# A change to a kernel

A Trainium2 kernel in raw Bass. Each change is traced through the code before it is run; then its result is given, and at the end why.

## The inputs

From the reference program:

~~~python
kernel_name = 'mk_metaformer_d1_conv_nchw128_r2_7d71d3'
_drawn_inputs = setup_inputs
def setup_inputs(seed: int=0):
    np.random.seed(seed)
    _w = jnp.asarray
    def _rec_inputs():
        import jax
        import jax.numpy as jnp
        _gk = jax.random.key(seed)
        x = 7.22e-05 + 1 * jax.random.normal(jax.random.fold_in(_gk, 1), (16, 64, 32, 32), jnp.float32)
        return x
    x = _rec_inputs()
    def _L0_conv_setup():
        import jax, jax.numpy as jnp
        import numpy as np
        from jax import lax
        def _conv2d_nchw(x, w, pad_h):
            return lax.conv_general_dilated(x, w, window_strides=(1, 1), padding=((pad_h, pad_h), (0, 0)), dimension_numbers=('NCHW', 'OIHW', 'NCHW'))
        key = jax.random.key(seed)
        ks = jax.random.split(key, 7)
        B, C, S, W = (16, 64, 32, 32)
        NH = 64
        return {'image': jax.random.normal(ks[0], (B, C, S, W), dtype=jnp.float32), 'w_itos': jax.random.normal(ks[1], (4 * NH, C, 3, 1), dtype=jnp.float32) * 0.05, 'b_itos': jax.random.normal(ks[2], (4 * NH,), dtype=jnp.float32) * 0.05, 'w_stos': jax.random.normal(ks[3], (4 * NH, NH, 3, 1), dtype=jnp.float32) * 0.05, 'b_stos': jax.random.normal(ks[4], (4 * NH,), dtype=jnp.float32) * 0.05, 'h0': jax.random.normal(ks[5], (NH, W, 1), dtype=jnp.float32), 'c0': jax.random.normal(ks[6], (NH, W, 1), dtype=jnp.float32)}
    _L0_conv_all = _L0_conv_setup()
    _L0_conv_in = {k: v for k, v in _L0_conv_all.items() if k in ('w_itos', 'b_itos', 'w_stos', 'b_stos', 'h0', 'c0')}
    del _L0_conv_all
    def _L0_ffn_setup():
        import jax, jax.numpy as jnp
        import numpy as np
        B, S, D, E, H, O, K = (256, 1024, 64, 32, 256, 64, 8)
        key = jax.random.key(seed)
        k0, k1, k2, k3 = jax.random.split(key, 4)
        x = jax.random.normal(k0, (B, S, D), dtype=jnp.float32)
        gate_w = jax.random.normal(k1, (E, D), dtype=jnp.float32) * (1.0 / np.sqrt(D))
        gate_b = jnp.zeros((E,), dtype=jnp.float32)
        weight1 = jax.random.uniform(k2, (E, D + 1, H), dtype=jnp.float32, minval=-1.0, maxval=1.0) * (1.0 / np.sqrt(D + 1))
        weight2 = jax.random.uniform(k3, (E, H + 1, O), dtype=jnp.float32, minval=-1.0, maxval=1.0) * (1.0 / np.sqrt(H + 1))
        return {'x': x, 'gate_w': gate_w, 'gate_b': gate_b, 'weight1': weight1, 'weight2': weight2}
    _L0_ffn_all = _L0_ffn_setup()
    _L0_ffn_in = {k: v for k, v in _L0_ffn_all.items() if k in ('gate_w', 'gate_b', 'weight1', 'weight2')}
    del _L0_ffn_all
    return {'x': x, 'L0_conv_w_itos': _L0_conv_in['w_itos'], 'L0_conv_b_itos': _L0_conv_in['b_itos'], 'L0_conv_w_stos': _L0_conv_in['w_stos'], 'L0_conv_b_stos': _L0_conv_in['b_stos'], 'L0_conv_h0': _L0_conv_in['h0'], 'L0_conv_c0': _L0_conv_in['c0'], 'L0_ffn_gate_w': _L0_ffn_in['gate_w'], 'L0_ffn_gate_b': _L0_ffn_in['gate_b'], 'L0_ffn_weight1': _L0_ffn_in['weight1'], 'L0_ffn_weight2': _L0_ffn_in['weight2']}
def setup_inputs(seed=0):
    import zlib
    import numpy as np
    out = dict(_drawn_inputs(seed))
    spreads = {'L0_ffn_gate_b': (0.0, 0.1)}
    factors = {'L0_conv_b_stos': 3.137,
     'L0_ffn_gate_w': 8.0,
     'L0_ffn_weight1': 8.0,
     'L0_ffn_weight2': 8.0}
    for name, (base, spread) in spreads.items():
        noise = np.random.default_rng([zlib.crc32(name.encode()), seed]).standard_normal(out[name].shape)
        drawn = base * np.exp(spread * noise) if base else spread * noise
        out[name] = jnp.asarray(drawn.astype(out[name].dtype))
    for name, factor in factors.items():
        out[name] = (out[name] * factor).astype(out[name].dtype)
    return out
~~~

## The kernel

This version passes the check below. Parts that the changes do not touch are left out, as marked.

~~~python
from contextlib import ExitStack
import concourse.bass as bass
from concourse import mybir
F32 = mybir.dt.float32
F16 = mybir.dt.float16
ACT = mybir.ActivationFunctionType
ALU = mybir.AluOpType
AX = mybir.AxisListType
B, C, S, W = 16, 64, 32, 32
E, K, H = 32, 8, 256
NB = B // 2
HALF_E = E // 2
COLS = NB * W
RT = 4
TOK = RT * W
NT = S // RT
NG = NB // 2
QUAD = 4
GATES = 4 * C
LAST = S - 1
GATE_ORDER = (3, 2, 0, 1)
O, F, I, G = range(4)
# ... lines 23 to 25 left out
N_TAPS = len(W_TAPS)
# ... lines 27 to 32 left out
DMA = 16
FIRST_PARTS = slice(0, 256), slice(256, 512), slice(512, 1024)
LOAD_STEPS = (1, 2), (1, 2), (1, 2), (1, 2), (1, 2), (1, 2), (0, 1, 2, 3), (0, 1, 2)
LAST_R = slice(0, 4), slice(4, 8), slice(8, 16)
# ... lines 37 to 40 left out
def half(h):
    return slice(C * h, C * h + C)
# ... lines 43 to 45 left out
def metaformer(nc, x, w_itos, b_itos, w_stos, b_stos, h0, c0, gate_w, gate_b, w1, w2, out, scratch0, scratch1):
    ctx = ExitStack()
    with ctx:
        def sb(name, shape, dt=F32):
            return ctx.enter_context(nc.sbuf_tensor(name, shape, dt))
        def sem(name):
            return ctx.enter_context(nc.semaphore(name))
        ident = sb("ident", [128, 128])
# ... lines 54 to 57 left out
        c_first = sb("c_first", [128, W])
        w_stack = sb("w_stack", [128, 2, N_TAPS, 128])
        w_hi = sb("w_hi", [128, N_TAPS, GATES], F16)
        w_lo = sb("w_lo", [128, N_TAPS, GATES], F16)
        b_rows = sb("b_rows", [4, 2, 2 * C])
        bias = sb("bias", [128, 4])
        gw_rows = sb("gw_rows", [2 * E, 2 * C])
        gw_mean = sb("gw_mean", [2 * E, 1])
        gw = sb("gw", [128, 2 * E])
        gbias = sb("gbias", [128, 1])
# ... lines 68 to 77 stand in the diff
        r0 = sb("r0", [128, 2, B])
        r0t = sb("r0t", [B, 2, TOK])
        rb_xr = sb("rb_xr", [128, 2, NB * TOK])
        rb = rb_xr[:, 0, :].rearrange("p (b t) -> p b t", b=NB)
        xr = rb_xr[:, 1, :].rearrange("p (s b w) -> p s b w", s=RT, b=NB)
        x_split = sb("x_split", [128, 2, 2, RT * COLS], F16)
        x_hi, x_lo = ([x_split[:, p, m, :].rearrange("p (s c) -> p s c", s=RT) for p in range(2)] for m in range(2))
        h_hi = [sb(f"h_hi{p}", [128, NB, PAD], F16) for p in range(2)]
        h_lo = [sb(f"h_lo{p}", [128, NB, PAD], F16) for p in range(2)]
        sg_i = sb("sg_i", [128, COLS])
        h32 = sb("h32", [128, 2, COLS])
        cell = sb("cell", [128, 2, COLS])
        fc = sb("fc", [128, COLS])
        xtok = sb("xtok", [128, NT, B, C])
        st1 = sb("st1", [128, B, BN])
        v1 = sb("v1", [128, 4, B])
        r1 = sb("r1", [128, 2, B])
        r1t = sb("r1t", [B, TOK])
        rbf = sb("rbf", [128, NG, TOK])
        lgr = sb("lgr", [128, 2, NG, TOK])
        lg = sb("lg", [128, NG, NT, TOK])
        cands = sb("cands", [128, NG, 2 * K])
        top = sb("top", [128, NG, K])
        top_e = sb("top_e", [128, NG, K])
        gb_max = sb("gb_max", [128, NG])
        gb_sub = sb("gb_sub", [128, NG])
        esum = sb("esum", [128, NG])
        rsum = sb("rsum", [128, NG])
        pooled = sb("pooled", [128, NG, C])
        pmean = sb("pmean", [128, NG])
        tail_room = sb("tail_room", [128, NG * NT * TOK])
        exps = [tail_room[:, NT * TOK * g:NT * TOK * g + NT * TOK] for g in range(NG)]
# ... lines 110 to 121 stand in the diff
        ps_t = psum[4:6]
        ps_lg, ps_r, ps_ig = psum[6], psum[6], psum[7][:, 0:COLS]
        W_BANKS, W_READY = (0, 0, 1, 2, 2), (2, 2, 3, 5, 5)
        PICK_BANKS = psum[4:6] + psum[0:2]
# ... lines 126 to 140 stand in the diff
        s_gate_centered = sem("s_gate_centered")
        s_gate_turned = sem("s_gate_turned")
        s_gate_kept = sem("s_gate_kept")
        s_raw_logits = sem("s_raw_logits")
        s_rsum = sem("s_rsum")
        s_w_sum = sem("s_w_sum")
        s_w_mean = sem("s_w_mean")
        s_x_weights = sem("s_x_weights")
        s_w_turned = sem("s_w_turned")
# ... lines 150 to 198 left out
        s_scaled_logits = sem("s_scaled_logits")
        s_last_logits = sem("s_last_logits")
        s_last_h = sem("s_last_h")
        s_last_x1 = sem("s_last_x1")
        s_gelu_table = sem("s_gelu_table")
        s_exp_table = sem("s_exp_table")
        s_early = sem("s_early")
        s_top = sem("s_top")
        s_sub = sem("s_sub")
# ... lines 208 to 214 stand in the diff
        s_picks_kept = sem("s_picks_kept")
        s_pooled = sem("s_pooled")
        s_centered = sem("s_centered")
        s_pooled_turned = sem("s_pooled_turned")
# ... lines 219 to 234 stand in the diff
        block = ctx.enter_context(nc.Block())
        @block.sync
        def _(q):
            def load_x(u, halves):
                for h in halves:
                    q.dma_start(xc[half(h), :, u, :], x_cm[h, :, :, u * TOK:u * TOK + TOK]).then_inc(s_x[u], DMA)
            def load_experts(n):
                m = n // 2
                some = slice(E // 8 * m, E // 8 * m + E // 8)
                if n % 2 == 0:
                    q.dma_start(w1s[half(m // 2 % 2), E // 4 * (m // 4) + E // 8 * (m % 2):][:, 0:E // 8, :],
                                w1[some, 0:C, :].rearrange("e c h -> c e h")).then_inc(s_expert_w_in, DMA)
                else:
                    q.dma_start(w2s[:, some, :, :], w2[some, 0:H, :].rearrange("e (j k) o -> j e k o", k=2)) \
                        .then_inc(s_expert_w_in, DMA)
            def spread_r0(u):
# ... lines 251 to 254 left out
                for h in range(2):
                    q.dma_start(rb[half(h), :, :], scratch0[u % 2].rearrange("(b h) t -> h b t", h=2)[h]
                                .partition_broadcast(C)).then_inc(s_rb_in, DMA)
            def spread_r1(u):
                q.wait_ge(s_r1_kept, u + 1)
                wait(q, s_rbf_in, QUAD * DMA * u)
# ... lines 261 to 263 left out
                r_g = scratch1.rearrange("(g q) t -> q g t", q=QUAD)
                for k in range(QUAD):
                    q.dma_start(rbf[E * k:E * k + E, :, :], r_g[k].partition_broadcast(E)).then_inc(s_rbf_in, DMA)
# ... lines 267 to 271 left out
            for h in range(2):
                q.dma_start(h_first[half(h), :], h0.rearrange("c w one -> c (w one)")).then_inc(s_init_in, DMA)
                q.dma_start(c_first[half(h), :], c0.rearrange("c w one -> c (w one)")).then_inc(s_init_in, DMA)
            for h in range(2):
                for n, b in enumerate((b_itos, b_stos)):
                    q.dma_start(b_rows[:, n, half(h)], b.rearrange("(g c) -> g c", c=C)).then_inc(s_bias_in, DMA)
            load_x(2, (0, 1))
            q.wait_ge(s_gate_zeroed, 1)
            for h in range(2):
# ... lines 281 to 289 stand in the diff
            for t in range(NT):
                if t > 1:
                    spread_r1(t - 2)
                for i in LOAD_STEPS[t]:
                    q.wait_ge(s_h32, RT * t + i + 1)
                    if t < 4:
                        load_x(4 + t, (i - LOAD_STEPS[t][0],))
                    else:
                        load_experts(piece)
# ... lines 299 to 304 stand in the diff
            for n, part in enumerate(FIRST_PARTS):
                q.wait_ge(s_y_sum, n + 1)
                q.dma_start(out_cm[0, :, 0, part], ys[0][half(0), part]).then_inc(s_out[0], DMA)
            for b in range(1, NB):
                q.wait_ge(s_y_sum, 2 * b + 3)
                q.dma_start(out_cm[0, :, b, :], ys[b][half(0), :]).then_inc(s_out[0], DMA)
            for h in range(2):
                q.wait_ge(s_out[h], (NB + 2) * DMA)
        @block.gpsimd
        def _(p):
            p.memset(gw_rows[:, :], 0.0).then_inc(s_gate_zeroed, 1)
            p.memset(ident[:, :], 0.0).then_inc(s_const, 1)
            p.wait_ge(s_const, 1)
            p.affine_select(out=ident[:, :], in_=ident[:, :], compare_op=ALU.not_equal, fill=1.0,
# ... lines 319 to 325 left out
            def residual(t, i):
# ... lines 327 to 329 left out
                p.tensor_tensor(here, here, h32[:, i % 2, :].rearrange("p (b w) -> p b w", w=W), ALU.add) \
                    .then_inc(s_x1, 1)
            def scale_rows(u, k):
                p.wait_ge(s_rb_in, 2 * DMA * u)
                p.wait_ge(s_x_lo, 2 * u + k - 1)
                toks = slice(2 * W * k, 2 * W * k + 2 * W)
                p.tensor_tensor(xr[:, 2 * k:2 * k + 2, :, :], xc[:, :, u, toks].rearrange("p b (s w) -> p s b w", w=W),
                                rb[:, :, toks].rearrange("p b (s w) -> p s b w", w=W), ALU.mult).then_inc(s_xr, 1)
            def lo_of_x(u, k):
                p.wait_ge(s_x_hi, 2 * u + k + 1)
                rows = slice(2 * k, 2 * k + 2)
                p.tensor_tensor(x_lo[u % 2][:, rows, :], xr[:, rows, :, :].rearrange("p s b w -> p s (b w)"),
                                x_hi[u % 2][:, rows, :], ALU.subtract).then_inc(s_x_lo, 1)
# ... lines 343 to 353 left out
            def scale_tokens(u, k):
                p.wait_ge(s_r1, u + 1)
                p.wait_ge(s_xtok, 2 * u + 2)
                here = xtok[:, u, 8 * k:8 * k + 8, :]
                p.tensor_tensor(here, here, r1[:, u % 2, 8 * k:8 * k + 8].unsqueeze(2).to_broadcast([128, 8, C]),
                                ALU.mult).then_inc(s_xtok_scaled, 1)
            p.wait_ge(s_const, 3)
            for k in range(2):
                p.wait_ge(s_x_var, 4 * k + 4)
                part = slice(8 * k, 8 * k + 8)
                p.tensor_tensor(r0[:, 0, part], v0[:, 3, part], pow_exp[:, part], ALU.pow).then_inc(s_r0, 1)
            p.wait_ge(s_bias_in, 4 * DMA)
            p.tensor_tensor(b_rows[:, 0, :], b_rows[:, 0, :], b_rows[:, 1, :], ALU.add).then_inc(s_bias_sum, 1)
            p.wait_ge(s_bias_sum, 1)
            p.wait_ge(s_init_in, 4 * DMA)
            p.tensor_copy(cell[:, 0, :].rearrange("p (b w) -> p b w", w=W),
                          c_first[:, :].unsqueeze(1).to_broadcast([128, NB, W])).then_inc(s_first_cell, 1)
            p.wait_ge(s_h_hi, 1)
            p.tensor_tensor(h_lo[0][:, :, 1:W + 1], h_first[:, :].unsqueeze(1).to_broadcast([128, NB, W]),
# ... lines 373 to 375 left out
            for t in range(NT):
# ... lines 377 to 393 left out
                    residual(t, 2)
                    if t + 1 < NT:
                        lo_of_x(t + 1, 0)
                if t > 0:
                    rsqrt1(t - 1)
                if t + 1 < NT:
                    residual(t, 3)
                    lo_of_x(t + 1, 1)
                if t > 0:
# ... lines 403 to 409 stand in the diff
            for k in range(2):
                p.wait_ge(s_r1, NT + 1 + k)
                scale_tokens(NT - 1, k)
            p.wait_ge(s_marked, 2)
            tokens = lg[:, 1, :, :].rearrange("p t k -> p (t k)")
            p.tensor_tensor(tokens, tokens, exps[1], ALU.subtract).then_inc(s_pick[1], 1)
        @block.scalar
        def _(a):
            def hi_of_x0():
                for k in range(2):
                    a.wait_ge(s_x0_turned, k + 1)
                    a.activation(x_hi[0][:, :, 4 * W * k:4 * W * k + 4 * W].rearrange("p s (b w) -> p s b w", w=W),
                                 ps_t[k][:, :].rearrange("p (b s w) -> p s b w", s=RT, w=W), ACT.Copy) \
                        .then_inc(s_x_hi, 1)
            def hi_of_x(u, k):
                a.wait_ge(s_xr, 2 * (u - 1) + k + 1)
                rows = slice(2 * k, 2 * k + 2)
                a.activation(x_hi[u % 2][:, rows, :], xr[:, rows, :, :].rearrange("p s b w -> p s (b w)"), ACT.Copy) \
                    .then_inc(s_x_hi, 1)
            def hi_part(slot, par):
                a.activation(h_hi[par][:, :, 1:W + 1], h32[:, slot, :].rearrange("p (b w) -> p b w", w=W), ACT.Copy) \
                    .then_inc(s_h_hi, 1)
            def step(n):
# ... lines 433 to 435 left out
                if n == LAST:
                    a.activation(pmean[:, :], pow_exp[:, 0:NG], ACT.Exp).then_inc(s_exp_table, 1)
# ... lines 438 to 453 left out
            def keep_tokens(u):
                for k in range(2):
                    a.wait_ge(s_x1_turned, 2 * u + k + 1)
                    a.activation(xtok[:, u, 8 * k:8 * k + 8, :].rearrange("p b c -> p (b c)"), ps_t[k][:, :], ACT.Copy) \
                        .then_inc(s_xtok, 1)
            def keep_r0t(u):
                a.wait_ge(s_r0_turned, u)
                wait(a, s_r0_stored, DMA * (u - 2))
                a.activation(r0t[:, u % 2, :], ps_r[0:B, 0:TOK], ACT.Copy).then_inc(s_r0_kept, 1)
            def keep_r1t(u):
                a.wait_ge(s_r1_turned, u + 1)
                wait(a, s_r1_stored, DMA * u)
                a.activation(r1t[:, :], ps_r[0:B, 0:TOK], ACT.Copy).then_inc(s_r1_kept, 1)
            def keep_logits(u):
                a.wait_ge(s_logits, u + 1)
                a.activation(lgr[:, u % 2, :, :].rearrange("p g t -> p (g t)"), ps_lg[:, :], ACT.Copy) \
# ... lines 470 to 475 left out
            a.activation(pmean[:, :], pow_exp[:, 0:NG], ACT.Sigmoid).then_inc(s_table, 1)
            a.wait_ge(s_conv_w_in, 4 * DMA)
            for m in range(2):
                for tap in range(2):
                    a.activation(w_stack[:, m, tap, 0:C], w_rows[:, m, 0, tap:3 * C:3], ACT.Identity,
                                 accum_out=w_sum[:, m, tap:tap + 1]).then_inc(s_w_sum, 1)
            a.wait_ge(s_w_sum, 4)
            a.activation(w_mean[:, :, :], w_sum[:, :, :], ACT.Copy, scale=-1.0 / C).then_inc(s_w_mean, 1)
            a.wait_ge(s_w_mean, 1)
            for n in X_TAPS:
                tap = W_TAPS[n][1]
                for m in range(2):
                    a.activation(w_stack[:, m, n, 0:C], w_rows[:, m, 0, tap:3 * C:3], ACT.Identity,
                                 bias=w_mean[:, m, tap:tap + 1]).then_inc(s_x_weights, 1)
            def hi_of_weights(n):
                a.wait_ge(s_w_turned, W_READY[n])
                a.activation(w_hi[:, n, :], ps_weights(n), ACT.Copy).then_inc(s_w_hi, 1)
# ... lines 493 to 496 left out
            a.activation(h_hi[0][:, :, 1:W + 1], h_first[:, :].unsqueeze(1).to_broadcast([128, NB, W]), ACT.Copy) \
# ... lines 498 to 502 left out
            a.activation(bias[:, :], pre[G][:, 0:4], ACT.Copy).then_inc(s_bias_kept, 1)
            a.wait_ge(s_bias_kept, 1)
            for t in range(NT):
# ... lines 506 to 512 left out
                if 0 < t and t + 2 < NT:
                    keep_r0t(t + 2)
                if t == 0:
                    hi_of_x(1, 0)
                elif t + 1 < NT:
                    hi_of_x(t + 1, 1)
                else:
                    keep_logits(NT - 2)
                step(RT * t + 3)
                if t == 0:
# ... lines 523 to 529 stand in the diff
            keep_tokens(NT - 1)
            def exponentials(g):
                a.wait_ge(s_top, 2 * g + 2)
                a.activation(gb_max[:, g:g + 1], top[:, g, 0:1], ACT.Identity, bias=gbias[:, :]).then_inc(s_sub, 1)
                a.wait_ge(s_sub, 2 * g + 1)
                a.activation(gb_sub[:, g:g + 1], gb_max[:, g:g + 1], ACT.Identity, bias=gbias[:, :], scale=-1.0) \
                    .then_inc(s_sub, 1)
                a.wait_ge(s_sub, 2 * g + 2)
                tokens = lg[:, g, :, :].rearrange("p t k -> p (t k)")
                a.activation(tokens if g == 1 else exps[g], tokens, ACT.Exp, bias=gb_sub[:, g:g + 1],
# ... lines 540 to 542 left out
            def keep_picks(g):
                if g > 1:
                    a.wait_ge(s_pooled, g - 1)
                for k in range(2):
                    a.wait_ge(s_picks_turned, 2 * g + k + 1)
                    a.activation(pick_t[:, g % 2, 4 * k:4 * k + 4, :].rearrange("p t e -> p (t e)"),
                                 PICK_BANKS[2 * (g % 2) + k][:, :], ACT.Copy).then_inc(s_picks_kept, 1)
            exponentials(0)
            exponentials(1)
            keep_picks(0)
            exponentials(2)
            exponentials(3)
            for g in range(1, NG):
                keep_picks(g)
# ... lines 557 to 575 stand in the diff
            for b in range(1, NB):
                a.wait_ge(s_y_sum, 2 * b + 3)
                a.dma_start(out_cm[1, :, b, :], ys[b][half(1), :]).then_inc(s_out[1], DMA)
        @block.vector
        def _(v):
            def variances(st, var, s_var, done, eps):
                v.tensor_tensor(var[:, 0, :], st[:, :, 1], st[:, :, 4], ALU.subtract).then_inc(s_var, 1)
                v.scalar_tensor_tensor(var[:, 1, :], st[:, :, 2], C * eps, st[:, :, 5], ALU.add, ALU.add) \
                    .then_inc(s_var, 1)
                v.wait_ge(s_var, done + 1)
# ... lines 586 to 588 left out
                v.scalar_tensor_tensor(var[:, 3, :], var[:, 1, :], 1.0 / C, var[:, 2, :], ALU.mult, ALU.add) \
                    .then_inc(s_var, 1)
            def stats0(u, banks, k, a=0, z=8):
                v.wait_ge(s_x_turned, 2 * u + k + 1)
                for b in range(a, z):
                    ins = v.bn_stats(st0[:, u % 2, 8 * k + b, :], banks[k][:, C * b:C * b + C])
                if z == 8:
                    ins.then_inc(s_x_stats, 1)
# ... lines 597 to 600 left out
            def scale_tokens0(k):
                v.wait_ge(s_r0, k + 1)
                v.tensor_tensor(xtok[:, 0, 8 * k:8 * k + 8, :], ps_t[k][:, :].rearrange("p (b c) -> p b c", c=C),
                                r0[:, 0, 8 * k:8 * k + 8].unsqueeze(2).to_broadcast([128, 8, C]), ALU.mult) \
                    .then_inc(s_x0_scaled, 1)
            def lo_of_x0(k):
                v.wait_ge(s_x_hi, k + 1)
                cols = slice(4 * W * k, 4 * W * k + 4 * W)
                v.tensor_tensor(x_lo[0][:, :, cols].rearrange("p s (b w) -> p s b w", w=W),
                                ps_t[k][:, :].rearrange("p (b s w) -> p s b w", s=RT, w=W),
                                x_hi[0][:, :, cols].rearrange("p s (b w) -> p s b w", w=W), ALU.subtract) \
                    .then_inc(s_x_lo, 1)
            def lo_part(n, slot, par):
                v.wait_ge(s_h_hi, n + 2)
                v.tensor_tensor(h_lo[par][:, :, 1:W + 1], h32[:, slot, :].rearrange("p (b w) -> p b w", w=W),
                                h_hi[par][:, :, 1:W + 1], ALU.subtract).then_inc(s_h_lo, 1)
            def new_state(n):
# ... lines 618 to 622 left out
                v.tensor_tensor(h32[:, par, :], cell[:, par, :], pre[O][:, 0:COLS], ALU.mult).then_inc(s_h32, 1)
            def new_cell(n):
# ... lines 625 to 627 left out
                for h in range(2):
                    v.tensor_tensor(ps_ig[half(h), :], sg_i[half(1 - h), :], pre[G][half(1 - h), 0:COLS], ALU.mult) \
# ... lines 630 to 634 left out
                v.tensor_tensor(cell[:, 1 - par, :], ps_ig, fc[:, :], ALU.add).then_inc(s_cell, 1)
# ... lines 636 to 638 left out
            def stats1(u, a, b):
                v.wait_ge(s_xtok, 2 * u + 2)
                for k in range(a, b):
                    ins = v.bn_stats(st1[:, k, :], xtok[:, u, k, :])
                if b == B:
                    ins.then_inc(s_x1_stats, 1)
# ... lines 645 to 648 left out
            def scale_logits(u):
                v.wait_ge(s_logits, u + 1)
                v.wait_ge(s_rbf_in, QUAD * DMA * (u + 1))
                v.tensor_tensor(lg[:, :, u, :], ps_lg[:, :].rearrange("p (g t) -> p g t", t=TOK), rbf[:, :, :],
# ... lines 653 to 656 left out
            for k in range(2):
                stats0(0, ps_t, k)
                v.wait_ge(s_x_stats, k + 1)
                part = slice(8 * k, 8 * k + 8)
                variances(st0[:, 0, part, :], v0[:, :, part], s_x_var, 4 * k, EPS_CONV)
            scale_tokens0(0)
            for n in H_TAPS[0:2]:
                lo_of_weights(n)
            scale_tokens0(1)
            for n in X_TAPS:
                lo_of_weights(n)
            lo_of_x0(0)
            lo_of_weights(H_TAPS[2])
            lo_of_x0(1)
            for k in range(2):
# ... lines 672 to 678 stand in the diff
                v.wait_ge(s_gate_centered, 2)
                for h in range(2):
                    blk = gw_rows[E * h:E * h + E, C * h:C * h + C]
                    v.tensor_scalar(blk, blk, gw_mean[E * h:E * h + E, :], None, ALU.subtract) \
                        .then_inc(s_gate_centered, 1)
# ... lines 684 to 690 stand in the diff
                    variances0(2)
                if i == 0 and 0 < t and u - 1 < NT:
                    variances0(u - 1)
                if i == 1 and t > 0:
                    stats1(t - 1, 8, 12)
                if i == 2 and t > 0:
                    variances1(t - 1, t)
                if i == 3 and u < NT:
                    stats0(u, ps_t, 1, 0, 4)
# ... lines 700 to 733 left out
            v.tensor_tensor(here, here, pre[O][:, 0:COLS].rearrange("p (b w) -> p b w", w=W), ALU.add) \
                .then_inc(s_last_x1, 1)
            best_early(NG - 1)
            wait(v, s_r1, NT - 1)
            for k in range(2):
                v.wait_ge(s_x1_turned, 2 * NT - 1 + k)
                for b in range(8):
                    ins = v.bn_stats(st1[:, 8 * k + b, :], ps_t[k][:, C * b:C * b + C])
                ins.then_inc(s_x1_stats, 1)
                v.wait_ge(s_x1_stats, NT + k)
                part = slice(8 * k, 8 * k + 8)
# ... lines 745 to 747 left out
            def best(g):
                v.wait_ge(s_r1_spread, g + 1)
                v.tensor_tensor(lg[:, g, NT - 2:NT, :], lgr[:, :, g, :],
# ... lines 751 to 771 left out
            v.wait_ge(s_early, NG)
# ... lines 773 to 781 left out
            mark(3)
            pick(3)
            v.wait_ge(s_rsum, NG)
            for g in range(NG):
                v.wait_ge(s_pooled, g + 1)
                v.tensor_scalar(pooled[:, g, :], POOL_BANKS[g][:, 0:C], rsum[:, g:g + 1], None, ALU.mult) \
                    .then_inc(s_centered, 1)
                v.wait_ge(s_centered, 3 * g + 1)
                v.tensor_reduce(pmean[:, g:g + 1], pooled[:, g, :], AX.X, ALU.add).then_inc(s_centered, 1)
# ... lines 791 to 807 stand in the diff
                                rsum[:, a:z].unsqueeze(2).to_broadcast([128, z - a, C]), ALU.mult).then_inc(s_o_n, 1)
            for n in range(2):
                v.wait_ge(s_y, n + 1)
                part = FIRST_PARTS[n]
                v.tensor_tensor(ys[0][:, part], Y_BANKS[6 - 6 * n][:, part], xc[:, 0, 2 * n:2 * n + 2, :].rearrange("p t k -> p (t k)"),
                                ALU.add).then_inc(s_y_sum, 1)
            for n in range(1, 2 * NB):
                b, k = n // 2, n % 2
                g, m = b // 2, b % 2
                done = 4 * g + 2 * k + m
                v.wait_ge(s_y, done + 2)
                v.tensor_tensor(ys[b][:, 512 * k:512 * k + 512], Y_BANKS[done % 8][:, :],
                                xc[:, b, 4 * k:4 * k + 4, :].rearrange("p t k -> p (t k)"), ALU.add).then_inc(s_y_sum, 1)
        @block.tensor
        def _(pe):
            def turn(out_, in_, rows):
                return pe.transpose(out_, in_, ident[0:rows, 0:rows])
            def products(gates, passes, first, s_done=None):
                for m, (w, tap, data) in enumerate(passes):
                    for gate in gates:
                        for h in range(2):
                            to = half(1 - h) if gate in SWAPPED else half(h)
                            ins = pe.matmul(pre[gate][to, 0:COLS], w[half(h), tap, C * GATE_ORDER[gate]:][:, 0:C],
                                            data[half(h)], start=first and m == 0,
                                            stop=s_done is not None and m == len(passes) - 1)
                        if s_done is not None and m == len(passes) - 1:
                            ins.then_inc(s_done[gate], 1)
# ... lines 835 to 857 left out
            def turn_in(banks, image):
                for k in range(2):
                    for b in range(4):
                        ins = turn(banks[k][:, 128 * b:128 * b + 128], image(4 * k + b), 128)
                    ins.then_inc(s_x_turned, 1)
            def turn_r0(u):
                pe.wait_ge(s_r0, u + 2)
                turn(ps_r[0:B, 0:TOK], r0[:, u % 2, :], 128).then_inc(s_r0_turned, 1)
            def turn_x1(u):
# ... lines 867 to 870 left out
                for k in range(2):
                    pe.wait_ge(s_x_stats, min(2 * (u + AHEAD) + k + 1, 2 * NT))
                    for b in range(4):
                        ins = turn(ps_t[k][:, 128 * b:128 * b + 128], xc[:, 4 * k + b, u, :], 128)
                    ins.then_inc(s_x1_turned, 1)
            def logits(u):
# ... lines 877 to 880 left out
                for j in range(2):
                    ins = pe.matmul(ps_lg[C * j:C * j + C, :], gw[:, :], xc[:, j::2, u, :], start=True, stop=True)
                ins.then_inc(s_logits, 1)
            def turn_r1(u):
                pe.wait_ge(s_r1, u + 1)
                turn(ps_r[0:B, 0:TOK], r1[:, u % 2, :], 128).then_inc(s_r1_turned, 1)
# ... lines 887 to 897 left out
                if i == 3 and t == 0:
                    pe.wait_ge(s_r0_kept, 1)
                    turn_r0(2)
            def between(t, i):
                if i == 0 and t == 0:
                    pe.wait_ge(s_x[2], 2 * DMA)
                    turn_in(ps_t, lambda b: xc[:, b, 2, :])
                if i == 0 and t > 0:
                    turn_x1(t - 1)
# ... lines 907 to 914 stand in the diff
                if i == 2 and t == NT - 1:
                    logits(NT - 2)
                if i == 2 and t + AHEAD < NT:
                    wait(pe, s_xtok, 2 * t)
                    pe.wait_ge(s_x_stats, 2 * (t + AHEAD))
                    pe.wait_ge(s_x[t + AHEAD], 2 * DMA)
# ... lines 921 to 927 stand in the diff
                    wait(pe, s_scaled_logits, t - 1)
                    turn_r0(t + 2)
            pe.wait_ge(s_const, 2)
            for k in range(2):
                pe.wait_ge(s_x0_in[k], 2 * DMA)
                for b in range(4):
                    ins = turn(ps_t[k][:, 128 * b:128 * b + 128], xc[:, 4 * k + b, 0, :], 128)
                ins.then_inc(s_x_turned, 1)
            def turn_weights(n):
                w, tap = W_TAPS[n]
                for m in range(2):
                    rows = w_rows[:, m, 1, tap:3 * C:3] if w else w_stack[:, m, n, 0:C]
                    for d in range(2):
                        ins = pe.matmul(ps_weights(n)[half(d), 128 * m:128 * m + 128], rows, ident[:, :], start=True, stop=True)
                ins.then_inc(s_w_turned, 1)
            def turn_x0(k):
                pe.wait_ge(s_x0_scaled, k + 1)
                for b in range(4):
                    ins = turn(ps_t[k][:, 128 * b:128 * b + 128],
                               xtok[:, 0, 8 * k + 2 * b:8 * k + 2 * b + 2, :].rearrange("p b c -> p (b c)"), 128)
                ins.then_inc(s_x0_turned, 1)
# ... lines 949 to 956 left out
            turn_in(psum[6:8], lambda b: xc[:, b, 1, :])
            turn_x0(1)
            pe.wait_ge(s_bias_sum, 1)
            turn(pre[G][:, 0:4], b_rows[:, 0, :], 4).then_inc(s_bias_turned, 1)
# ... lines 961 to 980 left out
            def spread(g, u):
                for q in range(QUAD):
                    c = QUAD * g + q
                    ins = pe.matmul(RB_BANKS[g][E * q:E * q + E, TOK * (u % 2):TOK * (u % 2) + TOK],
                                    r1[:, u % 2, c:c + 1].to_broadcast([128, E]), ident[:, :], start=True, stop=True)
                return ins
            def stay_busy(count):
                for _ in range(count):
                    turn(IDLE_BANK[:, 0:128], ident[:, :], 128)
            pe.wait_ge(s_cell, LAST)
            pe.wait_ge(s_r1, NT - 1)
            for g in range(NG):
                spread(g, NT - 2)
            for g in range(NG):
# ... lines 995 to 998 left out
            def turn_picks(g):
                pe.wait_ge(s_pick[g], 1)
                if g == 1:
                    pe.wait_ge(s_last_logits, NG)
                wait(pe, s_picks_kept, 2 * (g - 1))
                for k in range(2):
                    for m in range(4):
                        ins = turn(PICK_BANKS[2 * (g % 2) + k][:, 128 * m:128 * m + 128], lg[:, g, 4 * k + m, :], 128)
                    ins.then_inc(s_picks_turned, 1)
            def pool(g):
                pe.wait_ge(s_picks_kept, 2 * g + 2)
                pe.wait_ge(s_xtok_scaled, 2 * NT)
                for m in range(NT):
                    for k in range(QUAD):
                        ins = pe.matmul(POOL_BANKS[g][E * k:E * k + E, 0:C], pick_t[:, g % 2, m, E * k:E * k + E],
                                        xtok[:, m, QUAD * g + k, :], start=m == 0,
                                        stop=m == NT - 1)
                ins.then_inc(s_pooled, 1)
            turn_picks(0)
            stay_busy(7)
            pool(0)
            stay_busy(7)
            turn_picks(1)
            turn_picks(2)
            pool(1)
# ... lines 1024 to 1080 stand in the diff
                if k == 0 and g < 2:
                    pe.wait_ge(s_o_n, g + 1)
                if n >= 8:
                    pe.wait_ge(s_y_sum, 4 * g - 4 + k)
                for m in range(2):
                    if n + m == 6:
                        pe.wait_ge(s_y_sum, 1)
                    for part in (slice(0, 2), slice(2, 4)) if n + m == 0 else (slice(0, 4),):
                        bank = Y_BANKS[(n + m) % 8 if part.stop == 4 else 6]
                        for h in range(2):
                            rows = slice(C * m + E * h, C * m + E * h + E)
                            ins = pe.matmul(bank[half(h), TOK * part.start:TOK * part.stop], o_n[rows, g, :],
                                            lg[rows, g, 4 * k:4 * k + 4, :][:, part, :].rearrange("p t k -> p (t k)"),
                                            start=True, stop=True)
                        ins.then_inc(s_y, 1)
_INS = ["x", "L0_conv_w_itos", "L0_conv_b_itos", "L0_conv_w_stos", "L0_conv_b_stos", "L0_conv_h0", "L0_conv_c0",
        "L0_ffn_gate_w", "L0_ffn_gate_b", "L0_ffn_weight1", "L0_ffn_weight2"]
def kernel(**inputs):
# ... lines 1099 to 1107 left out
    args.append(nc.dram_tensor("out", (B, C, S, W), F32, kind="ExternalOutput").ap())
    args.append(nc.dram_tensor("scratch0", (2, B, TOK), F32, kind="Internal").ap())
    args.append(nc.dram_tensor("scratch1", (B, TOK), F32, kind="Internal").ap())
# ... lines 1111 to 1113 left out
~~~

## The check

Each version is built for the chip and then run in the instruction-level simulator with its race detector on. The run must end, and the outputs must be finite and agree with the reference within bounds. A version can fail by a data race, a semaphore race, a deadlock, NaN or inf, wrong values, a read of memory that it has not written, or a refusal by the build. The simulator fills memory that was never written with NaN and refuses most reads of bytes that still belong to an earlier tile. The race detector takes semaphore waits and drains, with what follows from them, as order. Queue order serves between TensorE's matmuls and transposes, except in the row-tile case below; on another engine it does not order a compute instruction's write after an earlier compute instruction's read, whatever the distance. It also counts as data races, when nothing orders them, two engines on one PSUM bank and 32-partition quadrant, reads included; two matmuls from different row tiles of one tiling mode into one bank and quadrant; and two Pool instructions in which different Q7 cores both read or both write the same 16 partitions, the cores being counted from each operand's start partition. A wait on an engine's compute instruction covers its earlier compute instructions. Most reads of SBUF or PSUM bytes last written under another tensor's name are refused, padding included.

## Change 1, to the kernel above

~~~diff
--- before.py
+++ after.py
@@ -68,10 +68,10 @@
         pow_exp = sb("pow_exp", [128, B])
         w1s = sb("w1s", [128, HALF_E, H])
         b1_rows = sb("b1_rows", [128, H])
-        row_expert = sb("row_expert", [128, E // 4, E])
+        row_expert = sb("row_expert", [128, E // 4, B])
         w2s = sb("w2s", [128, E, 2, C])
-        b2_rows = sb("b2_rows", [E, C])
-        b2 = sb("b2", [C, E])
+        b2_rows = sb("b2_rows", [128, C])
+        ident2 = sb("ident2", [128, C])
         xc = sb("xc", [128, NB, NT, TOK])
         st0 = sb("st0", [128, 2, B, BN])
         v0 = sb("v0", [128, 4, B])
@@ -110,12 +110,11 @@
         marked = x_split[:, :, :, :].rearrange("p a m k -> p (a m k)").bitcast(F32).rearrange("p (g k) -> p g k", g=2)
         ys = [tail_room[:, NT * TOK * b:NT * TOK * b + NT * TOK] for b in range(4)] + \
             [xtok[:, 2 + b, :, :].rearrange("p b c -> p (b c)") for b in range(4)]
-        hid = xtok[:, 0:2, :, :].rearrange("p a b c -> p (a b c)").rearrange("p (q h) -> p q h", h=H)
-        hid_t = rb_xr[:, :, :].rearrange("p a (q k j) -> p (a q) k j", k=2, j=128)
+        hid_t = xtok[:, 0, :, :].rearrange("p b c -> p (b c)").rearrange("p (g k n i) -> p g k n i", g=4, k=2, i=B)
         pick_t = rb_xr[:, :, :].rearrange("p a (t e) -> p a t e", e=128)
-        pool_t = w_stack[:, :, :, :].rearrange("p a n k -> p (a n k)")[:, 0:HALF_E * E].rearrange("p (e i) -> p e i", i=E)
-        o_img = h32[:, :, :].rearrange("p a k -> p (a k)")
-        o_t = lgr[0:C, 0, :, :].rearrange("p g (i e) -> p (g i) e", e=E)
+        w_room = w_stack[:, :, :, :].rearrange("p a n k -> p (a n k)")
+        pool_t = w_room[:, 0:HALF_E * B].rearrange("p (e i) -> p e i", i=B)
+        o_t = w_room[:, HALF_E * B:HALF_E * B + B * E].rearrange("p (i e) -> p i e", e=E)
         o_n = sg_i[:, :].rearrange("p (g c) -> p g c", c=C)
         psum = [ctx.enter_context(nc.psum_tensor(f"ps{i}", [128, 512], F32)) for i in range(8)]
         pre = psum[0:4]
@@ -126,15 +125,20 @@
         RB_BANKS = psum[1], psum[3], psum[7], psum[0]
         POOL_BANKS = psum[6], psum[3], psum[7], psum[2]
         IDLE_BANK = psum[2]
-        PT_BANK = psum[6]
+        PT_BANKS = psum[6:8]
         HID_BANKS = psum[0:2] + psum[4:6]
-        HT_BANKS = psum[2:4] + psum[6:8]
-        O_BANKS, OT_BANKS, OB_BANK = psum[0:2], psum[4:6], psum[0]
+        O_BANKS, OB_BANK = psum[2:4], psum[0]
         Y_BANKS = psum[6:8] + psum[2:4] + [psum[1]] + psum[4:6] + [psum[0]]
+        def turned_pool(r, last):
+            cols = PT_BANKS[last][0:C, 0:128 if last else 128 * (NG - 1)]
+            return cols.rearrange("p (i a r n) -> p r a n i", a=2, r=2, n=E // 4)[:, r, :, :, :]
+        def pool_cols(r, last):
+            images = slice(QUAD * (NG - 1), B) if last else slice(0, QUAD * (NG - 1))
+            return pool_t[half(r), :, images].rearrange("p (a n) i -> p a n i", a=2)
         def ps_weights(n):
             return psum[W_BANKS[n]][:, GATES * (n % 2 if n < 2 else (n - 3) % 2 if n > 2 else 0):][:, 0:GATES]
         s_const = sem("s_const")
-        s_pool_room = sem("s_pool_room")
+        s_o_room = sem("s_o_room")
         s_conv_w_in = sem("s_conv_w_in")
         s_gate_w_in = sem("s_gate_w_in")
         s_bias_kept = sem("s_bias_kept")
@@ -208,7 +212,7 @@
         s_exp = sem("s_exp")
         s_top_e = sem("s_top_e")
         s_marked = sem("s_marked")
-        s_b1_in = sem("s_b1_in")
+        s_b_in = sem("s_b_in")
         s_row_expert = sem("s_row_expert")
         s_pick = [sem(f"s_pick{g}") for g in range(NG)]
         s_picks_turned = sem("s_picks_turned")
@@ -219,16 +223,12 @@
         s_pool_t = sem("s_pool_t")
         s_hidden = sem("s_hidden")
         s_gelu = sem("s_gelu")
-        s_hid_turned = sem("s_hid_turned")
-        s_hid_t = sem("s_hid_t")
-        s_o_turned = sem("s_o_turned")
+        s_o = sem("s_o")
         s_o_t = sem("s_o_t")
         s_o_blocks = sem("s_o_blocks")
         s_o_n = sem("s_o_n")
         s_y = sem("s_y")
         s_y_sum = sem("s_y_sum")
-        s_o_img = sem("s_o_img")
-        s_o_img_kept = sem("s_o_img_kept")
         s_out = [sem(f"s_out{h}") for h in range(2)]
         x_cm = x.rearrange("(a b) c s w -> a c b (s w)", a=2)
         out_cm = out.rearrange("(a b) c s w -> a c b (s w)", a=2)
@@ -281,9 +281,6 @@
                 q.dma_start(gw_rows[E * h:E * h + E, C * h:C * h + C], gate_w).then_inc(s_gate_w_in, DMA)
             for k in range(QUAD):
                 q.dma_start(gbias[E * k:E * k + E, :], gate_b.unsqueeze(1)).then_inc(s_gate_w_in, DMA)
-            q.dma_start(b2_rows[:, :], w2[:, H, :]).then_inc(s_gate_w_in, DMA)
-            for k in range(4):
-                q.dma_start(b1_rows[E * k:E * k + E // 4, :], w1[E // 4 * k:E // 4 * k + E // 4, C, :]).then_inc(s_b1_in, DMA)
             load_x(3, (0, 1))
             spread_r0(1)
             piece = 0
@@ -299,6 +296,9 @@
                         piece += 1
                 if t + 2 < NT:
                     spread_r0(t + 2)
+            for k in range(4):
+                q.dma_start(b1_rows[E * k:E * k + E // 4, :], w1[E // 4 * k:E // 4 * k + E // 4, C, :]).then_inc(s_b_in, DMA)
+                q.dma_start(b2_rows[E * k:E * k + E // 4, :], w2[E // 4 * k:E // 4 * k + E // 4, H, :]).then_inc(s_b_in, DMA)
             for n in range(piece, 16):
                 wait(q, s_top, 2 * (n - piece))
                 load_experts(n)
@@ -403,7 +403,8 @@
                     scale_tokens(t - 1, 0)
                     scale_tokens(t - 1, 1)
                 else:
-                    p.memset(pool_t[:, :, :], 0.0).then_inc(s_pool_room, 1)
+                    p.memset(o_t[:, :, :], 0.0).then_inc(s_o_room, 1)
+                    p.tensor_tensor(ident2[:, :], ident[:, 0:C], ident[:, C:2 * C], ALU.add).then_inc(s_o_room, 1)
             for n, part in enumerate(LAST_R):
                 p.wait_ge(s_x1_var, 4 * NT + (0 if n < 2 else 4))
                 p.tensor_tensor(r1[:, (NT - 1) % 2, part], v1[:, 3, part], pow_exp[:, part], ALU.pow).then_inc(s_r1, 1)
@@ -523,7 +524,7 @@
                     hi_of_x(1, 1)
             for k in range(4):
                 rows = slice(E * k, E * k + E)
-                a.activation(row_expert[rows, :, :], ident[rows, E * k:E * k + E // 4].unsqueeze(2).to_broadcast([E, E // 4, E]),
+                a.activation(row_expert[rows, :, :], ident[rows, E * k:E * k + E // 4].unsqueeze(2).to_broadcast([E, E // 4, B]),
                              ACT.Copy).then_inc(s_row_expert, 1)
             keep_logits(NT - 1)
             a.wait_ge(s_x1_stats, NT + 1)
@@ -557,19 +558,12 @@
             a.wait_ge(s_rsum, NG)
             a.activation(gb_max[:, :], rsum[:, :], ACT.Gelu).then_inc(s_gelu_table, 1)
             a.wait_ge(s_pooled_turned, 1)
-            a.wait_ge(s_pool_room, 1)
             for r in range(2):
-                a.activation(pool_t[half(r), :, 0:B].rearrange("p (a n) i -> p a n i", a=2),
-                             PT_BANK[0:C, :].rearrange("p (i a r n) -> p r a n i", a=2, r=2, n=E // 4)[:, r, :, :, :],
-                             ACT.Copy).then_inc(s_pool_t, 1)
+                a.activation(pool_cols(r, 0), turned_pool(r, 0), ACT.Copy).then_inc(s_pool_t, 1)
             for k in range(4):
-                a.wait_ge(s_hidden, k + 1)
-                a.activation(hid[:, 2 * k:2 * k + 2, :].rearrange("p q h -> p (q h)"), HID_BANKS[k][:, :], ACT.Gelu) \
+                a.wait_ge(s_hidden, k // 2 + 1)
+                a.activation(hid_t[:, k, :, :, :].rearrange("p k n i -> p (k n i)"), HID_BANKS[k][:, 0:H], ACT.Gelu) \
                     .then_inc(s_gelu, 1)
-            for m in range(2):
-                a.wait_ge(s_o_img, m + 1)
-                a.activation(o_img[:, 4 * C * m:4 * C * m + 4 * C], O_BANKS[m][:, 0:4 * C], ACT.Copy) \
-                    .then_inc(s_o_img_kept, 1)
             for n, part in enumerate(FIRST_PARTS):
                 a.wait_ge(s_y_sum, n + 1)
                 a.dma_start(out_cm[1, :, 0, part], ys[0][half(1), part]).then_inc(s_out[1], DMA)
@@ -672,7 +666,7 @@
                 stats0(1, psum[6:8], k)
             variances0(1)
             def center_gate():
-                v.wait_ge(s_gate_w_in, (2 + QUAD + 1) * DMA)
+                v.wait_ge(s_gate_w_in, (2 + QUAD) * DMA)
                 v.tensor_reduce(gw_mean[:, :], gw_rows[:, :], AX.X, ALU.add).then_inc(s_gate_centered, 1)
                 v.wait_ge(s_gate_centered, 1)
                 v.tensor_scalar(gw_mean[:, :], gw_mean[:, :], 1.0 / C, None, ALU.mult).then_inc(s_gate_centered, 1)
@@ -684,7 +678,6 @@
             def keep_gate():
                 v.wait_ge(s_gate_turned, 1)
                 v.tensor_copy(gw[:, :], ps_lg[:, 256:256 + 2 * E]).then_inc(s_gate_kept, 1)
-                v.tensor_copy(b2[:, :], ps_lg[0:C, 384:384 + E]).then_inc(s_gate_kept, 1)
             def between(t, i):
                 u = t + AHEAD
                 if i == 2 and t == 0:
@@ -791,17 +784,14 @@
                 v.wait_ge(s_centered, 3 * g + 2)
                 v.scalar_tensor_tensor(pooled[:, g, :], pmean[:, g:g + 1].to_broadcast([128, C]), -1.0 / C,
                                        pooled[:, g, :], ALU.mult, ALU.add).then_inc(s_centered, 1)
+            v.wait_ge(s_pooled_turned, 2)
+            for r in range(2):
+                v.tensor_copy(pool_cols(r, 1), turned_pool(r, 1)).then_inc(s_pool_t, 1)
+            v.wait_ge(s_o_room, 2)
             for k in range(4):
-                v.wait_ge(s_hid_turned, k + 1)
-                v.tensor_copy(hid_t[:, 2 * k:2 * k + 2, :, :].rearrange("p q k j -> p (q k j)"), HT_BANKS[k][:, :]) \
-                    .then_inc(s_hid_t, 1)
-            for m in range(2):
-                v.wait_ge(s_o_turned, m + 1)
-                experts = slice(HALF_E * m, HALF_E * m + HALF_E)
-                v.tensor_tensor(o_t[:, :, experts].rearrange("p i (q j) -> p i q j", j=QUAD),
-                                OT_BANKS[m][0:C, :].rearrange("p (q j i) -> p i q j", q=4, j=QUAD)[:, 0:B, :, :],
-                                b2[:, experts].rearrange("p (q j) -> p q j", j=QUAD).unsqueeze(1)
-                                .to_broadcast([C, B, 4, QUAD]), ALU.add).then_inc(s_o_t, 1)
+                v.wait_ge(s_o, k + 1)
+                v.tensor_copy(o_t[half(k % 2), :, E // 4 * k:E // 4 * k + E // 4],
+                              O_BANKS[k // 2][half(k % 2), 0:128].rearrange("p (n i) -> p i n", i=B)).then_inc(s_o_t, 1)
             v.wait_ge(s_o_blocks, 1)
             for a, z in ((0, 1), (1, NG)):
                 v.tensor_tensor(o_n[:, a:z, :], OB_BANK[:, C * a:C * z].rearrange("p (g c) -> p g c", c=C),
@@ -907,8 +897,7 @@
                 if i == 3 and t == 0:
                     pe.wait_ge(s_r0_kept, 2)
                     pe.wait_ge(s_gate_centered, 4)
-                    turn(ps_lg[:, 256:256 + 2 * E], gw_rows[:, :], 2 * E)
-                    turn(ps_lg[0:C, 384:384 + E], b2_rows[:, :], E).then_inc(s_gate_turned, 1)
+                    turn(ps_lg[:, 256:256 + 2 * E], gw_rows[:, :], 2 * E).then_inc(s_gate_turned, 1)
                 if i == 1 and t > 1:
                     pe.wait_ge(s_r1_kept, t - 1)
                     logits(t - 2)
@@ -921,7 +910,7 @@
                     turn_in(ps_t, lambda b: xc[:, b, t + AHEAD, :])
                 if i == 2 and 0 < t and t + 2 < NT:
                     if t < 2:
-                        pe.wait_ge(s_gate_kept, 2)
+                        pe.wait_ge(s_gate_kept, 1)
                         pe.wait_ge(s_r0_kept, t + 1)
                     else:
                         pe.wait_ge(s_r1_kept, t - 1)
@@ -1024,57 +1013,48 @@
             turn_picks(3)
             pool(2)
             pool(3)
-            pe.wait_ge(s_b1_in, 4 * DMA)
+            pe.wait_ge(s_b_in, 8 * DMA)
             pe.wait_ge(s_row_expert, 4)
+            def columns(k):
+                return row_expert[E * k:E * k + E // 4, :, :].rearrange("p n i -> p (n i)")
             def first_bias(m):
                 for k in range(4):
-                    pe.matmul(HID_BANKS[k][:, H * m:H * m + H],
-                              row_expert[E * k:E * k + E // 4, QUAD * m:QUAD * m + QUAD, :].rearrange("p j i -> p (j i)"),
-                              b1_rows[E * k:E * k + E // 4, :], start=m == 0, stop=False)
+                    pe.matmul(HID_BANKS[k][:, 128 * m:128 * m + 128], b1_rows[E * k:E * k + E // 4, m::2], columns(k),
+                              start=m == 0, stop=False)
+            def second_bias():
+                for k in range(4):
+                    pe.matmul(O_BANKS[k // 2][half(k % 2), 0:128], b2_rows[E * k:E * k + E // 4, :], columns(k),
+                              start=True, stop=False)
             for g in range(NG):
                 if g == NG - 1:
                     first_bias(0)
                 pe.wait_ge(s_centered, 3 * g + 3)
-                ins = turn(PT_BANK[0:C, 128 * g:128 * g + 128], pooled[:, g, :], 128)
-            ins.then_inc(s_pooled_turned, 1)
+                ins = turn(PT_BANKS[g // (NG - 1)][0:C, 128 * (g % (NG - 1)):][:, 0:128], pooled[:, g, :], 128)
+                if g > 1:
+                    ins.then_inc(s_pooled_turned, 1)
             first_bias(1)
+            second_bias()
             pe.wait_ge(s_expert_w_in, 16 * DMA)
-            pe.wait_ge(s_pool_t, 2)
+            pe.wait_ge(s_pool_t, 4)
             for a in range(2):
-                for m in range(2):
-                    for r in range(2):
-                        k = 2 * a + r
-                        for j in range(QUAD):
-                            e = E // 4 * a + QUAD * m + j
-                            ins = pe.matmul(HID_BANKS[k][E * j:E * j + E, H * m:H * m + H], pool_t[half(r), e, :],
-                                            w1s[half(r), e, :], start=False, stop=m == 1)
-                        if m == 1:
-                            ins.then_inc(s_hidden, 1)
+                for n in range(E // 4):
+                    for m in range(2):
+                        for r in range(2):
+                            e = E // 4 * a + n
+                            ins = pe.matmul(HID_BANKS[2 * a + r][:, 128 * m + B * n:][:, 0:B], w1s[half(r), e, m::2],
+                                            pool_t[half(r), e, :], start=False, stop=n == E // 4 - 1 and m == 1)
+                ins.then_inc(s_hidden, 1)
             for k in range(4):
                 pe.wait_ge(s_gelu, k + 1)
-                for m in range(4):
-                    ins = turn(HT_BANKS[k][:, 128 * m:128 * m + 128],
-                               hid[:, 2 * k + m // 2, m % 2::2], 128)
-                ins.then_inc(s_hid_turned, 1)
-            for q in range(E // QUAD):
-                if q % 2 == 0:
-                    pe.wait_ge(s_hid_t, q // 2 + 1)
-                for k in range(2):
-                    for j in range(QUAD):
-                        ins = pe.matmul(O_BANKS[q // 4][E * j:E * j + E, C * (q % 4):C * (q % 4) + C],
-                                        hid_t[:, q, k, E * j:E * j + E], w2s[:, QUAD * q + j, k, :],
-                                        start=q % 4 + k == 0, stop=q % 4 == 3 and k == 1)
-                if q % 4 == 3:
-                    ins.then_inc(s_o_img, 1)
-            for m in range(2):
-                pe.wait_ge(s_o_img_kept, m + 1)
-                for q in range(4):
-                    ins = turn(OT_BANKS[m][0:C, 128 * q:128 * q + 128], o_img[:, C * (4 * m + q):][:, 0:C], 128)
-                ins.then_inc(s_o_turned, 1)
-            pe.wait_ge(s_o_t, 2)
+                for n in range(E // 4):
+                    for m in range(2):
+                        ins = pe.matmul(O_BANKS[k // 2][half(k % 2), B * n:B * n + B], w2s[:, E // 4 * k + n, m, :],
+                                        hid_t[:, k, m, n, :], start=False, stop=n == E // 4 - 1 and m == 1)
+                ins.then_inc(s_o, 1)
+            pe.wait_ge(s_o_t, 4)
             for g in range(NG):
-                ins = turn(OB_BANK[:, C * g:C * g + C],
-                           o_t[:, QUAD * g:QUAD * g + QUAD, :].rearrange("p i e -> p (i e)"), C)
+                ins = pe.matmul(OB_BANK[:, C * g:C * g + C], o_t[:, QUAD * g:QUAD * g + QUAD, :].rearrange("p i e -> p (i e)"),
+                                ident2[:, :], start=True, stop=True)
             ins.then_inc(s_o_blocks, 1)
             for n in range(0, 2 * NB, 2):
                 g, k = n // 4, n // 2 % 2
~~~

### Trace

1. Hunks in diff order.
 - Buffers: `row_expert` goes from [128,8,32] to [128,8,16], `b2_rows` becomes [128,64], `b2` goes, `ident2` [128,64] comes.
 - Views: `hid_t` moves to `xtok[:, 0]`. `pool_t` (256 words) and `o_t` (512 words) share `w_stack`. `hid` and `o_img` go.
 - Banks: `PT_BANKS` 6,7; `O_BANKS` 2,3; `HT_BANKS` and `OT_BANKS` go. Helpers `turned_pool` and `pool_cols` are new.
 - Semaphores: `s_o_room`, `s_b_in`, `s_o` are new; the `s_hid_*`, `s_o_img*`, `s_o_turned`, `s_b1_in` and `s_pool_room` ones go.
 - Sync: bias-row loads move after the step loop. Pool: memset of `o_t`, sum into `ident2`.
 - ACT: 12-image pool copy, gelu straight into `hid_t`. DVE: gate wait 6·16, no `b2` copy, 4-image pool copy, four `o_t` copies.
 - PE: one gate turn, `s_gate_kept` 1, swapped operand roles, final sum through `ident2`.

2. Space and views. `row_expert` shrinks by 512 bytes, `b2` frees 128, `ident2` adds 256, so the total falls. `w_stack` holds 2·N_TAPS·128 words. `W_BANKS` has five entries, so N_TAPS is 5 and there are 1280 words; `pool_t` and `o_t` end at 768. `hid_t` needs 4·2·8·16 = 1024 words, which is exactly B·C.

3. Does the memset of `o_t` hit live weights? The `else` belongs to `if t > 0`, so it runs once, at t=0, after `residual(t, 3)`, which consumes `h32`. Its wait is in a left-out line, but that state can exist only after PE ran `products` with all turned weights. PE reads `w_stack` in `turn_weights`, and ACT's `hi_of_weights` waits `s_w_turned` before the products. The region moves from words 0–511 to 256–767, still inside `w_stack`, which those same turns read. `ident2` adds two halves of `ident`, complete by Pool's `p.wait_ge(s_const, 3)`; both operands start at partition 0, so each Q7 core keeps its own partitions.

4. Gate counts. Printed increments on `s_gate_w_in` are now 2 + 4, matching `(2 + QUAD) * DMA`. `s_gate_kept` gets one increment and PE waits 1. `s_gate_turned` sits on the single remaining turn.

5. Bias rows. Eight DMAs raise `s_b_in` by 128, and PE waits `8 * DMA`. Only partitions 32k..32k+7 are written, and only those are read by `b1_rows[E * k:E * k + E // 4, m::2]`, `b2_rows[...]` and `columns(k)`. No unwritten row is touched.

6. Pooled transposes. g=0,1,2 go to bank 6 at columns 0, 128, 256; g=3 goes to bank 7 at 0. DVE reads `POOL_BANKS` 6,3,7,2. Turn 0 follows `s_centered` 3, after the bank 6 read; turn 3 follows 12, after the bank 7 read. Increments come at g=2 and g=3. Does ACT's read of bank 6 at value 1 collide with turn 3? That turn writes bank 7; DVE reads bank 7 only at value 2. No shared bank remains.

7. Pool mapping. Column 32i + 16a + 8r + n goes to `pool_t[half(r), 8a+n, i]`. `load_experts` puts experts 0–7 in half 0 at 0–7, 8–15 in half 1 at 0–7, and 16 onward at index 8, which agrees. ACT fills images 0–11 and DVE 12–15, so all 16 columns are written without a memset; dropping `s_pool_room` on ACT is therefore harmless. PE waits `s_pool_t` 4 = 2 + 2, the full count.

8. Hidden layer. `first_bias(0)` starts banks 0,1,4,5 and sets columns 0–127; `first_bias(1)` with start False overwrites 128–255 because the bits were cleared for the whole bank, as the Trainium skill's PSUM page says. out[h, 128m+16n+i] = b1[8k+n, 2h+m]. The main matmul uses `w1s[half(r), e, m::2]` with a 16-column moving operand at 128m+16n: first trip a=0,n=0,m=0,r=0 into bank 0 columns 0–15; middle a=0,n=4,m=1,r=1 into bank 1 columns 192–207; last a=1,n=7,m=1,r=1 into bank 5 columns 240–255. Every column already holds its bias.

9. Row tiles there. r=0 and r=1 write different banks. The bias uses 32-row tiles and the main product 64-row tiles, which are different tiling modes, so the rule on row tiles of one mode does not apply and TensorE order serves.

10. Gelu. `s_hidden` rises once per a, on the last matmul; ACT waits `k // 2 + 1`. A wait covers earlier PE instructions, so both banks of that a are finished, and PE meanwhile writes 4,5 while ACT reads 0,1. `hid_t` overlays `xtok[:, 0]`, last read in `pool(3)`, which precedes the hidden matmuls on PE.

11. Second layer. Could `second_bias` clash in bank 2? k=0 uses row tile 0 into partitions 0–63, k=1 row tile 32 into 64–127: separate quadrants, and each start clears only its own. DVE's last reads of banks 3 and 2 precede `s_centered` 12, which PE has waited. The later K=128 products wait `s_gelu`, which descends from hidden matmuls queued behind `second_bias`, so that order is by semaphore.

12. `w2s[:, 8k+n, m, :]` holds row 2j+m, matching `hid_t` partition j and m. Output lands at columns 16n+i. DVE reads bank 2 partitions 0–63 at `s_o` 1 while PE fills 64–127 for k=1: quadrants differ. For k=2,3 the bank is 3.

13. Final sum. Expert 8k+n occupies `half(k%2)` of `o_t`, and the opposite half is the memset zero. `ident2` has a one where p mod 64 equals c, so the K=128 matmul yields [(i e), c] correctly. DVE waited `s_o_room` 2 before its copies, and PE waits `s_o_t` 4, so PE inherits order after both Pool writes. Bank 0 was released by `s_gelu`.

14. Output banks. `Y_BANKS` is 6,7,2,3,1,4,5,0. Bank 6 and 7 reads end before `s_pool_t` 4; 2 and 3 before `s_o_t` 4; 1,4,5 before `s_gelu` 4. Bank 0 is index 7, first used at n=6, after n=4 waited `s_o_n` 2. The removed `s_hid_t` and `s_o_img_kept` waits guarded copies that no longer exist.

15. Cycles. PE's last turn needs `s_centered` 12, which DVE reaches before waiting `s_pooled_turned` 2; ACT needs only 1. The gelu, `s_o`, `s_o_t`, `s_o_blocks` chain runs one way.

16. Weighing: no fault followed. The riskiest new access is DVE reading half of bank 2 while PE writes the other half, settled by `half(k % 2)` putting them in different quadrants. Next is `o_t` over `w_stack`, settled by its position after `residual(t, 3)`. Left-out lines are the remaining doubt. The forecast is a pass.

Verdict before the run: it passes the check (chance of passing: 86 in 100).

### Result

The version passed the check. It also gave the right result on a Trainium2 chip.

## Why change 1 passed

A near version failed with a data race:

~~~text
PsumBankConflict: PSUM bank conflict (core 0): Activation READ(ps6) and the earlier DVE READ(ps6) both use PSUM bank 6, partitions 0-31, and nothing orders them: the earlier instruction is DVE instruction #576 and engine Activation is only synchronized with DVE instructions through #575.
Prior Instruction I-2136 : DVE TensorCopy wait:S[s_pooled_turned]>=1 out=[dt.float32@w_stack_set+81920:[[1280, 64], [1, 256]]] in=[dt.float32@ps6_set+8:[[512, 64], [16, 2], [1, 8], [32, 16]]]  update:S[s_pool_t]++1
[cut]
~~~

From that version to this one:

~~~diff
--- before.py
+++ after.py
@@ -126,10 +126,14 @@
         POOL_BANKS = psum[6], psum[3], psum[7], psum[2]
         IDLE_BANK = psum[2]
-        PT_BANK = psum[6]
+        PT_BANKS = psum[6:8]
         HID_BANKS = psum[0:2] + psum[4:6]
         O_BANKS, OB_BANK = psum[2:4], psum[0]
         Y_BANKS = psum[6:8] + psum[2:4] + [psum[1]] + psum[4:6] + [psum[0]]
-        def turned_pool(r):
-            return PT_BANK[0:C, :].rearrange("p (i a r n) -> p r a n i", a=2, r=2, n=E // 4)[:, r, :, :, :]
+        def turned_pool(r, last):
+            cols = PT_BANKS[last][0:C, 0:128 if last else 128 * (NG - 1)]
+            return cols.rearrange("p (i a r n) -> p r a n i", a=2, r=2, n=E // 4)[:, r, :, :, :]
+        def pool_cols(r, last):
+            images = slice(QUAD * (NG - 1), B) if last else slice(0, QUAD * (NG - 1))
+            return pool_t[half(r), :, images].rearrange("p (a n) i -> p a n i", a=2)
         def ps_weights(n):
             return psum[W_BANKS[n]][:, GATES * (n % 2 if n < 2 else (n - 3) % 2 if n > 2 else 0):][:, 0:GATES]
@@ -555,6 +559,6 @@
             a.activation(gb_max[:, :], rsum[:, :], ACT.Gelu).then_inc(s_gelu_table, 1)
             a.wait_ge(s_pooled_turned, 1)
-            a.activation(pool_t[half(0), :, :].rearrange("p (a n) i -> p a n i", a=2), turned_pool(0), ACT.Copy) \
-                .then_inc(s_pool_t, 1)
+            for r in range(2):
+                a.activation(pool_cols(r, 0), turned_pool(r, 0), ACT.Copy).then_inc(s_pool_t, 1)
             for k in range(4):
                 a.wait_ge(s_hidden, k // 2 + 1)
@@ -781,6 +785,7 @@
                 v.scalar_tensor_tensor(pooled[:, g, :], pmean[:, g:g + 1].to_broadcast([128, C]), -1.0 / C,
                                        pooled[:, g, :], ALU.mult, ALU.add).then_inc(s_centered, 1)
-            v.wait_ge(s_pooled_turned, 1)
-            v.tensor_copy(pool_t[half(1), :, :].rearrange("p (a n) i -> p a n i", a=2), turned_pool(1)).then_inc(s_pool_t, 1)
+            v.wait_ge(s_pooled_turned, 2)
+            for r in range(2):
+                v.tensor_copy(pool_cols(r, 1), turned_pool(r, 1)).then_inc(s_pool_t, 1)
             v.wait_ge(s_o_room, 2)
             for k in range(4):
@@ -1025,10 +1030,11 @@
                     first_bias(0)
                 pe.wait_ge(s_centered, 3 * g + 3)
-                ins = turn(PT_BANK[0:C, 128 * g:128 * g + 128], pooled[:, g, :], 128)
-            ins.then_inc(s_pooled_turned, 1)
+                ins = turn(PT_BANKS[g // (NG - 1)][0:C, 128 * (g % (NG - 1)):][:, 0:128], pooled[:, g, :], 128)
+                if g > 1:
+                    ins.then_inc(s_pooled_turned, 1)
             first_bias(1)
             second_bias()
             pe.wait_ge(s_expert_w_in, 16 * DMA)
-            pe.wait_ge(s_pool_t, 2)
+            pe.wait_ge(s_pool_t, 4)
             for a in range(2):
                 for n in range(E // 4):
~~~

The easiest place to break was the evacuation of the turned pooled values, which ACT and DVE share. Here each engine has its own bank: `PT_BANKS = psum[6:8]`. PE turns g = 0, 1, 2 into bank 6 and g = 3 into bank 7 through `PT_BANKS[g // (NG - 1)]`. ACT waits `s_pooled_turned` 1 and reads bank 6 only; DVE waits 2 and reads bank 7 only. The two reads need no order, and PE resumes after `pe.wait_ge(s_pool_t, 4)`, two increments from each engine.

The near version kept all four turns in one `PT_BANK`. ACT ran `turned_pool(0)` and DVE `turned_pool(1)`, both after `s_pooled_turned` 1. The message names the pair: an Activation read of ps6 and DVE `TensorCopy` I-2136 reading `ps6_set+8`, both on partitions 0-31, with nothing ordering them. Different columns do not help, because the rule goes by bank and 32-partition quadrant, reads included. The check states this, and the Trainium skill's PSUM page reports the same for a ScalarE read with a VectorE read on trn2, with error status and mostly wrong data. The near version on a chip: not run.

The trace in hindsight. Step 6 decided it: "bank 7 only at value 2", with ACT on bank 6. Step 16 ranked the bank 2 halves and the `o_t` overlay as riskiest, while the near version broke at step 6's place. Recounted: `s_pool_t` 2 + 2 = 4, `s_b_in` 8 DMAs, `pool_t` and `o_t` end at 256 + 512 = 768 of 1280 words, as the message's row step 1280 agrees. Step 3 rested partly on a wait in left-out lines; step 7's expert order does not, since `load_experts` places each piece by its number and the printed `piece` counter, with the closing `range(piece, 16)`, covers 0 to 15 once. The pass leaves no conflict reported at either place, and the chip run gave right values.

To carry over. When a change lets ScalarE and VectorE share the evacuation of one PSUM result, check that their reads fall in different banks or quadrants, or are ordered by a semaphore; disjoint columns of one bank still conflict.
